# Node window narrowed from 128 to 96, with the per-chunk base and span test rewritten around min and max reductions

A Trainium2 kernel in raw Bass, reviewed for correctness before it was run.

## The reference

~~~python
import numpy as np
import jax
import jax.numpy as jnp
def _softmax(x, axis=-1):
    return jax.nn.softmax(x, axis=axis)
def _gelu(x):
    return jax.nn.gelu(x, approximate=True)
def _silu(x):
    return jax.nn.silu(x)
def _sigmoid(x):
    return jax.nn.sigmoid(x)
def _layernorm(x, axis=-1, eps=1e-05):
    m = jnp.mean(x, axis=axis, keepdims=True)
    v = jnp.var(x, axis=axis, keepdims=True)
    return (x - m) / jnp.sqrt(v + eps)
def _scatter_add(tgt, idx, src, axis=0):
    return tgt.at[idx].add(src)
def _segment_sum(src, seg, n):
    return jax.ops.segment_sum(src, seg, n)
kernel_name = 'mk_gnn_resnorm_d1_gnn_r8_8ea0ef'
def setup_inputs(seed: int=0):
    np.random.seed(seed)
    _w = jnp.asarray
    def _rec_inputs():
        import jax
        import jax.numpy as jnp
        _gk = jax.random.key(seed)
        x = -0.0001006 + 1 * jax.random.normal(jax.random.fold_in(_gk, 1), (6250, 96), jnp.float32)
        src = jax.random.randint(jax.random.fold_in(_gk, 2), (100000,), 0, 6250, jnp.int32)
        dst = jax.random.randint(jax.random.fold_in(_gk, 3), (100000,), 0, 6250, jnp.int32)
        _o = jnp.argsort(dst, stable=True)
        src = src[_o]
        dst = dst[_o]
        edge_attr_96 = 5.93493e-05 + 1.00006 * jax.random.normal(jax.random.fold_in(_gk, 11), (100000, 96), jnp.float32)
        return (x, src, dst, edge_attr_96)
    x, src, dst, edge_attr_96 = _rec_inputs()
    def _L0_gnn_setup():
        import jax, jax.numpy as jnp
        import numpy as np
        N_NODES = 6250
        N_EDGES = 100000
        NIN = 96
        NOUT = 96
        key = jax.random.key(seed)
        ks = jax.random.split(key, 10)
        s = 1.0 / np.sqrt(NIN)
        so = 1.0 / np.sqrt(NOUT)
        return {'x': jax.random.normal(ks[0], (N_NODES, NIN), dtype=jnp.float32), 'edge_index': jax.random.randint(ks[1], (2, N_EDGES), 0, N_NODES, dtype=jnp.int64), 'edge_attr': jax.random.normal(ks[2], (N_EDGES, NIN), dtype=jnp.float32), 'W_edge': jax.random.uniform(ks[3], (NIN, NIN), jnp.float32, -s, s), 'b_edge': jax.random.uniform(ks[4], (NIN,), jnp.float32, -s, s), 'eps': jnp.zeros((), dtype=jnp.float32), 'W1': jax.random.uniform(ks[5], (NOUT, NIN), jnp.float32, -s, s), 'b1': jax.random.uniform(ks[6], (NOUT,), jnp.float32, -s, s), 'W2': jax.random.uniform(ks[7], (NOUT, NOUT), jnp.float32, -so, so), 'b2': jax.random.uniform(ks[8], (NOUT,), jnp.float32, -so, so)}
    _L0_gnn_all = _L0_gnn_setup()
    _L0_gnn_in = {k: v for k, v in _L0_gnn_all.items() if k in ('W_edge', 'b_edge', 'eps', 'W1', 'b1', 'W2', 'b2')}
    del _L0_gnn_all
    return {'x': x, 'src': src, 'dst': dst, 'edge_attr_96': edge_attr_96, 'L0_gnn_W_edge': _L0_gnn_in['W_edge'], 'L0_gnn_b_edge': _L0_gnn_in['b_edge'], 'L0_gnn_eps': _L0_gnn_in['eps'], 'L0_gnn_W1': _L0_gnn_in['W1'], 'L0_gnn_b1': _L0_gnn_in['b1'], 'L0_gnn_W2': _L0_gnn_in['W2'], 'L0_gnn_b2': _L0_gnn_in['b2']}
def reference(x, src, dst, edge_attr_96, L0_gnn_W_edge, L0_gnn_b_edge, L0_gnn_eps, L0_gnn_W1, L0_gnn_b1, L0_gnn_W2, L0_gnn_b2):
    import jax
    import jax.numpy as jnp
    def _L0_gnn_ref(x, edge_index, edge_attr, W_edge, b_edge, eps, W1, b1, W2, b2):
        import jax, jax.numpy as jnp
        import numpy as np
        N_NODES = 6250
        N_EDGES = 100000
        NIN = 96
        NOUT = 96
        ea = edge_attr @ W_edge.T + b_edge
        src, dst = (edge_index[0], edge_index[1])
        msg = jax.nn.relu(x[src] + ea)
        aggr = jax.ops.segment_sum(msg, dst, num_segments=N_NODES)
        h = (1.0 + eps) * x + aggr
        h = jax.nn.relu(h @ W1.T + b1)
        return h @ W2.T + b2
    edge_index = jnp.stack([src, dst])
    x = _layernorm(x + _L0_gnn_ref(x, edge_index, edge_attr_96, L0_gnn_W_edge, L0_gnn_b_edge, L0_gnn_eps, L0_gnn_W1, L0_gnn_b1, L0_gnn_W2, L0_gnn_b2), axis=-1)
    return x
_drawn_inputs = setup_inputs
def setup_inputs(seed=0):
    import zlib
    import numpy as np
    out = dict(_drawn_inputs(seed))
    spreads = {}
    factors = {'L0_gnn_b1': 4.893}
    for name, (base, spread) in spreads.items():
        noise = np.random.default_rng([zlib.crc32(name.encode()), seed]).standard_normal(out[name].shape)
        drawn = base * np.exp(spread * noise) if base else spread * noise
        out[name] = jnp.asarray(drawn.astype(out[name].dtype))
    for name, factor in factors.items():
        out[name] = (out[name] * factor).astype(out[name].dtype)
    return out
~~~

## The kernel before

This version passed the check below.

~~~python
from contextlib import ExitStack
import concourse.bass as bass
from concourse import mybir
F32 = mybir.dt.float32
I32 = mybir.dt.int32
ALU = mybir.AluOpType
ACT = mybir.ActivationFunctionType
AX_X = mybir.AxisListType.X
P = 128
K = 8
HALF = 4
W = 128
SLOTS = 6
LN_EPS = 1e-5
def build_gnn(nc, x, src, dst, edge_attr, w_edge, b_edge, eps, w1, b1, w2, b2, out):
    N, F = x.shape
    E = src.shape[0]
    CHUNK = P * K
    FULL = E // CHUNK
    REST = E - FULL * CHUNK
    KL = 6
    PL = REST // KL
    CHUNKS = FULL + 1
    ROUNDS = FULL // SLOTS
    assert PL * KL == REST and PL <= P and PL % 16 == 0 and CHUNKS <= P
    NB = -(-N // W)
    XT = N // P
    XREST = N - P * XT
    XGROUPS = XT // HALF
    assert NB % 2 == 1 and CHUNKS % 2 == 0
    assert XGROUPS * HALF == XT and SLOTS % 2 == 0 and 3 <= SLOTS and ROUNDS * SLOTS <= FULL
    TAIL = N - W
    def shape_of(t):
        return (PL, KL) if isinstance(t, int) and t == CHUNKS - 1 else (P, K)
    def within(t, low, high):
        return not isinstance(t, int) or low <= t < high
    def since(v, low):
        return not isinstance(v, int) or v >= low
    def steps(eng, step, last):
        for t in range(SLOTS):
            step(t, t, 1)
        with eng.Fori(1, ROUNDS) as i:
            for s in range(SLOTS):
                step(i * SLOTS + s, s, i + 1)
        for t in range(ROUNDS * SLOTS, last):
            step(t, t % SLOTS, t // SLOTS + 1)
    def all_nodes(eng, node_pass, v0):
        node_pass(v0, 0, 0)
        node_pass(v0 + 1, 1, W)
        with eng.Fori(1, NB // 2) as q:
            for j in range(2):
                node_pass(q * 2 + (v0 + j), j, q * (2 * W) + j * W)
        node_pass(v0 + NB - 1, 0, TAIL)
    with ExitStack() as ctx:
        def sb(name, shape, dt=F32):
            return ctx.enter_context(nc.sbuf_tensor(name, shape, dt))
        def ps(name, shape=(P, 512)):
            return ctx.enter_context(nc.psum_tensor(name, list(shape), F32))
        def sem(name):
            return ctx.enter_context(nc.semaphore(name))
        src_idx = [sb(f"src_idx{s}", [P, K], I32) for s in range(SLOTS)]
        dst_idx = [sb(f"dst_idx{s}", [P, K], I32) for s in range(SLOTS)]
        attr = [sb(f"attr{s}", [P, K, F]) for s in range(SLOTS)]
        x_src = [sb(f"x_src{s}", [P, K, F]) for s in range(SLOTS)]
        attr_t = [sb(f"attr_t{h}", [F + 1, HALF * P]) for h in range(2)]
        msg = [sb(f"msg{m}", [P, K, F]) for m in range(2)]
        dst_f = sb("dst_f", [P, K])
        dst_rel = sb("dst_rel", [P, K])
        onehot = sb("onehot", [P, K, W])
        sums_t = sb("sums_t", [F, NB * W])
        x_rows = sb("x_rows", [P, XT, F])
        x_rest = sb("x_rest", [P, F])
        dst_rows = sb("dst_rows", [CHUNKS, CHUNK], I32)
        dst_off = sb("dst_off", [CHUNKS, CHUNK])
        first = sb("first", [CHUNKS, 1])
        first_wide = sb("first_wide", [CHUNKS, P])
        off_max = sb("off_max", [CHUNKS, 1])
        off_min = sb("off_min", [CHUNKS, 1])
        over = sb("over", [CHUNKS, 1])
        under = sb("under", [CHUNKS, 1])
        outside = sb("outside", [CHUNKS, 1])
        chunk_base = sb("chunk_base", [P, CHUNKS])
        chunk_base_i = sb("chunk_base_i", [1, CHUNKS], I32)
        base_steps = sb("base_steps", [1, CHUNKS + 1])
        widest = sb("widest", [1, 1])
        uncovered = sb("uncovered", [1, 1])
        spread_i = sb("spread_i", [1, 1], I32)
        uncovered_i = sb("uncovered_i", [1, 1], I32)
        window_base_i = sb("window_base_i", [P, NB], I32)
        window_base = sb("window_base", [P, NB])
        col_i = sb("col_i", [P, P], I32)
        row_i = sb("row_i", [P, 1], I32)
        ident = sb("ident", [P, P])
        ones = sb("ones", [P, 1])
        w_in = [sb(f"w_in{j}", [F, F]) for j in range(3)]
        w_edge_t = sb("w_edge_t", [F + 1, F])
        w1_t = sb("w1_t", [F, F])
        w2_t = sb("w2_t", [F + 1, F])
        b1_col = sb("b1_col", [F, 1])
        eps_col = sb("eps_col", [F, 1])
        eps1_col = sb("eps1_col", [F, 1])
        x_win = [sb(f"x_win{j}", [W, F]) for j in range(2)]
        hid_t = sb("hid_t", [F + 1, W])
        res = [sb(f"res{j}", [W, F]) for j in range(2)]
        stats = sb("stats", [W, 6])
        mean_var = [sb(f"mean_var{j}", [W, 2]) for j in range(2)]
        ln_eps = sb("ln_eps", [W, 1])
        std = [sb(f"std{j}", [W, 1]) for j in range(2)]
        rstd = [sb(f"rstd{j}", [W, 1]) for j in range(2)]
        y = [sb(f"y{j}", [W, F]) for j in range(2)]
        tp = [ps(f"tp{h}") for h in range(2)]
        ep = [ps(f"ep{h}") for h in range(2)]
        win = ps("win")
        hid = ps("hid")
        mlp = ps("mlp")
        col_f = ps("col_f", (P, P))
        src_loaded = [sem(f"src_loaded{s}") for s in range(SLOTS)]
        dst_loaded = [sem(f"dst_loaded{s}") for s in range(SLOTS)]
        attr_loaded = [sem(f"attr_loaded{s}") for s in range(SLOTS)]
        gathered = [sem(f"gathered{s}") for s in range(SLOTS)]
        sp_steps = sem("sp_steps")
        pool_steps = sem("pool_steps")
        act_steps = sem("act_steps")
        dve_steps = sem("dve_steps")
        pe_steps = sem("pe_steps")
        rows_loaded = sem("rows_loaded")
        weights_loaded = sem("weights_loaded")
        bias_loaded = sem("bias_loaded")
        x_loaded = sem("x_loaded")
        iotas_made = sem("iotas_made")
        consts = sem("consts")
        ident_made = sem("ident_made")
        checked = sem("checked")
        check_summed = sem("check_summed")
        check_ready = sem("check_ready")
        w_turned = sem("w_turned")
        w_ready = sem("w_ready")
        eps_ready = sem("eps_ready")
        x_turned = sem("x_turned")
        sums_begun = sem("sums_begun")
        turned = sem("turned")
        copied = sem("copied")
        projected = sem("projected")
        added = sem("added")
        relued = sem("relued")
        dst_taken = sem("dst_taken")
        rel_made = sem("rel_made")
        onehot_made = sem("onehot_made")
        window_summed = sem("window_summed")
        window_added = sem("window_added")
        x_win_loaded = [sem(f"x_win_loaded{j}") for j in range(2)]
        hid_done = sem("hid_done")
        hid_ready = sem("hid_ready")
        mlp_done = sem("mlp_done")
        res_ready = sem("res_ready")
        stats_made = sem("stats_made")
        mean_ready = sem("mean_ready")
        std_ready = sem("std_ready")
        rstd_ready = sem("rstd_ready")
        y_ready = sem("y_ready")
        stored = sem("stored")
        CHECKS = 4
        CONSTS = 8
        LAST_START = E - CHUNK
        BASES = slice(P, P + CHUNKS)
        block = ctx.enter_context(nc.Block())
        @block.sync
        def _(sp):
            def load(start, s, pc, kc):
                n = pc * kc
                sp.dma_start(src_idx[s][0:pc, 0:kc],
                             src[bass.ds(start, n)].rearrange("(p k) -> p k", k=kc)).then_inc(src_loaded[s], 16)
                sp.dma_start(dst_idx[s][0:pc, 0:kc],
                             dst[bass.ds(start, n)].rearrange("(p k) -> p k", k=kc)).then_inc(dst_loaded[s], 16)
                sp.dma_start(attr[s][0:pc, 0:kc, :],
                             edge_attr[bass.ds(start, n), :].rearrange("(p k) f -> p k f", k=kc)
                             ).then_inc(attr_loaded[s], 16)
            for s in range(SLOTS):
                load(s * CHUNK, s, P, K)
            with sp.Fori(1, ROUNDS) as i:
                for s in range(SLOTS):
                    start = sp.snap(i * (SLOTS * CHUNK) + s * CHUNK)
                    sp.wait_ge(gathered[s], i * (16 * K))
                    sp.sem_inc(sp_steps, 1)
                    sp.wait_ge(turned, i * (2 * SLOTS) + (2 * (s - SLOTS) + 2))
                    sp.sem_inc(sp_steps, 1)
                    sp.wait_ge(dst_taken, i * SLOTS + (s - SLOTS + 1))
                    sp.sem_inc(sp_steps, 1)
                    load(start, s, P, K)
            for t in range(ROUNDS * SLOTS, CHUNKS):
                s, u = t % SLOTS, t - SLOTS
                sp.wait_ge(gathered[s], 16 * K * (t // SLOTS))
                sp.wait_ge(turned, 2 * u + 2)
                sp.wait_ge(dst_taken, u + 1)
                load(t * CHUNK, s, *shape_of(t))
        @block.gpsimd
        def _(pool):
            nc.gpsimd.iota(col_i[:], pattern=[[1, P]], base=0, channel_multiplier=0).then_inc(iotas_made, 1)
            nc.gpsimd.iota(row_i[:], pattern=[[0, 1]], base=0, channel_multiplier=1).then_inc(iotas_made, 1)
            nc.gpsimd.iota(window_base_i[:], pattern=[[W, NB]], base=0, channel_multiplier=0).then_inc(iotas_made, 1)
            def gather(s, pc, kc):
                for k in range(kc):
                    nc.gpsimd.indirect_dma_start(
                        out=x_src[s][0:pc, k, :], out_offset=None, in_=x,
                        in_offset=bass.IndirectOffsetOnAxis(ap=src_idx[s][0:pc, k:k + 1], axis=0),
                    ).then_inc(gathered[s], 16)
            for s in range(SLOTS):
                pool.wait_ge(src_loaded[s], 16)
                gather(s, P, K)
            with pool.Fori(1, ROUNDS) as i:
                for s in range(SLOTS):
                    pool.wait_ge(added, i * (2 * SLOTS) + (2 * (s - SLOTS) + 2))
                    pool.wait_ge(src_loaded[s], i * 16 + 16)
                    pool.sem_inc(pool_steps, 1)
                    gather(s, P, K)
            for t in range(ROUNDS * SLOTS, CHUNKS):
                s = t % SLOTS
                pool.wait_ge(added, 2 * (t - SLOTS) + 2)
                pool.wait_ge(src_loaded[s], 16 * (t // SLOTS + 1))
                gather(s, *shape_of(t))
        @block.scalar
        def _(act):
            act.dma_start(dst_rows[0:FULL, :], dst[0:FULL * CHUNK].rearrange("(t e) -> t e", e=CHUNK)
                          ).then_inc(rows_loaded, 16)
            act.dma_start(dst_rows[FULL:CHUNKS, :], dst[LAST_START:E].rearrange("(t e) -> t e", e=CHUNK)
                          ).then_inc(rows_loaded, 16)
            for j, w in enumerate((w_edge, w1, w2)):
                act.dma_start(w_in[j][:], w).then_inc(weights_loaded, 16)
            act.dma_start(w_edge_t[F:F + 1, :], b_edge.rearrange("(a f) -> a f", a=1)).then_inc(bias_loaded, 16)
            act.dma_start(w2_t[F:F + 1, :], b2.rearrange("(a f) -> a f", a=1)).then_inc(bias_loaded, 16)
            act.dma_start(b1_col[:], b1.rearrange("(f a) -> f a", a=1)).then_inc(bias_loaded, 16)
            act.dma_start(eps_col[:], eps.rearrange("(a b) -> a b", a=1).to_broadcast([F, 1])
                          ).then_inc(bias_loaded, 16)
            act.dma_start(x_rows[:], x[0:P * XT, :].rearrange("(p j) f -> p j f", j=XT)).then_inc(x_loaded, 16)
            act.dma_start(x_rest[0:XREST, :], x[P * XT:N, :]).then_inc(x_loaded, 16)
            act.wait_ge(eps_ready, 1)
            by_tile = sums_t[:, 0:P * XT].rearrange("f (p j) -> f j p", j=XT)
            for g in range(XGROUPS + 1):
                act.wait_ge(x_turned, g + 1)
                if g < XGROUPS:
                    to = by_tile[:, g * HALF:g * HALF + HALF, :]
                    of = tp[g % 2][0:F, :].rearrange("f (j p) -> f j p", p=P)
                else:
                    to, of = sums_t[:, P * XT:N], tp[g % 2][0:F, 0:XREST]
                nc.scalar.activation(to, of, ACT.Copy, scale=eps1_col[:, 0:1]).then_inc(sums_begun, 1)
            def copy_half(t, h):
                pc, kc = shape_of(t)
                n = min(kc - h * HALF, HALF)
                act.wait_ge(turned, 2 * t + (h + 1))
                if within(t, 1, CHUNKS):
                    act.wait_ge(projected, 2 * t + (h - 1))
                nc.scalar.activation(
                    attr_t[h][0:F, :].rearrange("f (k p) -> f k p", p=P)[:, 0:n, 0:pc],
                    tp[h][0:F, :].rearrange("f (k p) -> f k p", p=P)[:, 0:n, 0:pc],
                    ACT.Copy).then_inc(copied, 1)
            def relu_half(t, s, h):
                pc, kc = shape_of(t)
                half = msg[s % 2][0:pc, h * HALF:min(kc, h * HALF + HALF), :]
                act.wait_ge(added, 2 * t + (h + 1))
                nc.scalar.activation(half, half, ACT.Relu).then_inc(relued, 1)
            def hidden(v):
                act.wait_ge(hid_done, v + 1)
                if since(v, 1):
                    act.wait_ge(mlp_done, v + 0)
                nc.scalar.activation(hid_t[0:F, :], hid[0:F, 0:W], ACT.Relu, bias=b1_col[:, 0:1]
                                     ).then_inc(hid_ready, 1)
            def root(v, j):
                act.wait_ge(mean_ready, v + 1)
                nc.scalar.activation(std[j][:], mean_var[j][:, 1:2], ACT.Sqrt, bias=ln_eps[:, 0:1]
                                     ).then_inc(std_ready, 1)
            def load_x(v, j, node):
                if since(v, 2):
                    act.wait_ge(res_ready, v - 1)
                    act.sem_inc(act_steps, 1)
                act.dma_start(x_win[j][:], x[bass.ds(node, W), :]).then_inc(x_win_loaded[j], 16)
            def store(v, j, node):
                act.wait_ge(y_ready, v + 1)
                act.sem_inc(act_steps, 1)
                if since(v, 1):
                    act.wait_ge(stored, v * 16)
                    act.sem_inc(act_steps, 1)
                act.dma_start(out[bass.ds(node, W), :], y[j][:]).then_inc(stored, 16)
            def base(v):
                return act.value_load(chunk_base_i[0:1, bass.ds(v, 1)], min_val=0, max_val=TAIL)
            def one_window(t, s, uses):
                if within(t, 3, CHUNKS + 3):
                    root(t - 3, (s - 3) % 2)
                if within(t, 2, CHUNKS + 2):
                    hidden(t - 2)
                if within(t, 0, CHUNKS):
                    copy_half(t, 0)
                    copy_half(t, 1)
                if within(t, 1, CHUNKS + 1):
                    relu_half(t - 1, (s - 1) % SLOTS, 0)
                    relu_half(t - 1, (s - 1) % SLOTS, 1)
                    load_x(t - 1, (s - 1) % 2, base(t - 1))
                if within(t, 3, CHUNKS + 3):
                    store(t - 3, (s - 3) % 2, base(t - 3))
            def all_windows(t, s, uses):
                if within(t, 0, CHUNKS):
                    copy_half(t, 0)
                    copy_half(t, 1)
                if within(t, 1, CHUNKS + 1):
                    relu_half(t - 1, (s - 1) % SLOTS, 0)
                    relu_half(t - 1, (s - 1) % SLOTS, 1)
            def node_pass(v, j, node):
                load_x(v, j, node)
                hidden(v)
                root(v, j)
                store(v, j, node)
            act.wait_ge(check_ready, CHECKS)
            spread = act.value_load(spread_i[0:1, 0:1], min_val=0, max_val=2 * CHUNKS)
            missing = act.value_load(uncovered_i[0:1, 0:1], min_val=0, max_val=3)
            with act.If(spread == 0):
                steps(act, one_window, CHUNKS + 3)
                with act.If(missing != 0):
                    all_nodes(act, node_pass, CHUNKS)
                    act.wait_ge(stored, 16 * (CHUNKS + NB))
                    act.sem_inc(act_steps, 1)
                act.wait_ge(stored, 16 * CHUNKS)
                act.sem_inc(act_steps, 1)
            with act.Else():
                steps(act, all_windows, CHUNKS + 1)
                all_nodes(act, node_pass, 0)
                act.wait_ge(stored, 16 * NB)
                act.sem_inc(act_steps, 1)
        @block.vector
        def _(dve):
            nc.vector.memset(ones[:], 1.0).then_inc(consts, 1)
            nc.vector.memset(ln_eps[:], LN_EPS).then_inc(consts, 1)
            for a in (attr_t[0], attr_t[1], hid_t):
                nc.vector.memset(a[F:F + 1, :], 1.0).then_inc(consts, 1)
            if NB * W > N:
                nc.vector.memset(sums_t[:, N:NB * W], 0.0).then_inc(consts, 1)
            dve.wait_ge(iotas_made, 3)
            nc.vector.tensor_tensor(ident[:], col_i[:], row_i[:].to_broadcast([P, P]),
                                    ALU.is_equal).then_inc(ident_made, 1)
            nc.vector.tensor_copy(col_f[:], col_i[:]).then_inc(consts, 1)
            nc.vector.tensor_copy(window_base[:], window_base_i[:]).then_inc(consts, 1)
            dve.wait_ge(rows_loaded, 32)
            nc.vector.tensor_scalar(first[:], dst_rows[:, 0:1], float(TAIL), None, ALU.min).then_inc(checked, 1)
            dve.wait_ge(checked, 1)
            nc.vector.tensor_copy(first_wide[:], first[:].to_broadcast([CHUNKS, P])).then_inc(checked, 1)
            nc.vector.tensor_scalar(dst_off[:], dst_rows[:], first[:], None, ALU.subtract).then_inc(checked, 1)
            dve.wait_ge(checked, 3)
            nc.vector.tensor_reduce(off_max[:], dst_off[:], AX_X, ALU.max).then_inc(checked, 1)
            nc.vector.tensor_reduce(off_min[:], dst_off[:], AX_X, ALU.min).then_inc(checked, 1)
            dve.wait_ge(checked, 5)
            nc.vector.tensor_scalar(over[:], off_max[:], float(W - 1), None, ALU.is_gt).then_inc(checked, 1)
            nc.vector.tensor_scalar(under[:], off_min[:], 0.0, None, ALU.is_lt).then_inc(checked, 1)
            dve.wait_ge(checked, 7)
            nc.vector.tensor_tensor(outside[:], over[:], under[:], ALU.add).then_inc(checked, 1)
            dve.wait_ge(check_summed, 1)
            nc.vector.tensor_copy(spread_i[:], win[0:1, 0:1]).then_inc(check_ready, 1)
            nc.vector.tensor_copy(chunk_base_i[:], win[0:1, BASES]).then_inc(check_ready, 1)
            nc.vector.tensor_copy(chunk_base[:], win[:, BASES]).then_inc(check_ready, 1)
            dve.wait_ge(check_ready, 3)
            nc.vector.tensor_tensor(base_steps[:, 1:CHUNKS], chunk_base[0:1, 1:CHUNKS],
                                    chunk_base[0:1, 0:CHUNKS - 1], ALU.subtract).then_inc(checked, 1)
            nc.vector.tensor_scalar(base_steps[:, 0:1], chunk_base[0:1, 0:1], float(W), None,
                                    ALU.add).then_inc(checked, 1)
            nc.vector.tensor_scalar(base_steps[:, CHUNKS:CHUNKS + 1], chunk_base[0:1, CHUNKS - 1:CHUNKS],
                                    -1.0, float(TAIL + W), ALU.mult, ALU.add).then_inc(checked, 1)
            dve.wait_ge(checked, 11)
            nc.vector.tensor_reduce(widest[:], base_steps[:], AX_X, ALU.max).then_inc(checked, 1)
            dve.wait_ge(checked, 12)
            nc.vector.tensor_scalar(uncovered_i[:], widest[:], float(W), None, ALU.is_gt).then_inc(check_ready, 1)
            dve.wait_ge(bias_loaded, 64)
            nc.vector.tensor_scalar(eps1_col[:], eps_col[:], 1.0, None, ALU.add).then_inc(eps_ready, 1)
            dve.wait_ge(w_turned, 3)
            for j, w_t in enumerate((w_edge_t, w1_t, w2_t)):
                nc.vector.tensor_copy(w_t[0:F, :], ep[0][0:F, j * P:j * P + F]).then_inc(w_ready, 1)
            def add_half(t, s, h):
                pc, kc = shape_of(t)
                k0, k1 = h * HALF, min(kc, h * HALF + HALF)
                dve.wait_ge(projected, 2 * t + (h + 1))
                nc.vector.tensor_tensor(msg[s % 2][0:pc, k0:k1, :],
                                        ep[h][0:pc, 0:(k1 - k0) * F].rearrange("p (k f) -> p k f", f=F),
                                        x_src[s][0:pc, k0:k1, :], ALU.add).then_inc(added, 1)
            def take_dst(t, s, uses, base, to):
                pc, kc = shape_of(t)
                dve.wait_ge(dst_loaded[s], uses * 16)
                nc.vector.tensor_scalar(to[0:pc, 0:kc], dst_idx[s][0:pc, 0:kc], base[0:pc, :], None,
                                        ALU.subtract).then_inc(dst_taken, 1)
            def make_onehot(t):
                pc, kc = shape_of(t)
                nc.vector.tensor_tensor(onehot[0:pc, 0:kc, :],
                                        col_f[0:pc, :].unsqueeze(1).to_broadcast([pc, kc, W]),
                                        dst_rel[0:pc, 0:kc].unsqueeze(2).to_broadcast([pc, kc, W]),
                                        ALU.is_equal).then_inc(onehot_made, 1)
            def add_window(node):
                nc.vector.tensor_tensor(sums_t[:, bass.ds(node, W)], sums_t[:, bass.ds(node, W)],
                                        win[0:F, 0:W], ALU.add).then_inc(window_added, 1)
            def add_chunk(t, s, uses, windows):
                pc, kc = shape_of(t)
                dve.wait_ge(gathered[s], uses * (16 * K) - 16 * (K - kc))
                if within(t, 2, CHUNKS):
                    dve.wait_ge(window_summed, t * windows - windows)
                add_half(t, s, 0)
                add_half(t, s, 1)
            def residual(v, j):
                dve.wait_ge(mlp_done, v + 1)
                dve.wait_ge(x_win_loaded[j], v * 8 + (16 - 8 * j))
                if since(v, 2):
                    dve.wait_ge(y_ready, v - 1)
                nc.vector.tensor_tensor(res[j][:], mlp[:, 0:F], x_win[j][:], ALU.add).then_inc(res_ready, 1)
                dve.wait_ge(res_ready, v + 1)
                if since(v, 1):
                    dve.wait_ge(mean_ready, v + 0)
                nc.vector.bn_stats(stats[:], res[j][:]).then_inc(stats_made, 1)
                dve.wait_ge(stats_made, v + 1)
                dve.sem_inc(dve_steps, 1)
                nc.vector.bn_aggr(mean_var[j][:], stats[:]).then_inc(mean_ready, 1)
            def norm(v, j):
                dve.wait_ge(std_ready, v + 1)
                nc.vector.reciprocal(rstd[j][:], std[j][:]).then_inc(rstd_ready, 1)
                dve.wait_ge(rstd_ready, v + 1)
                if since(v, 2):
                    dve.wait_ge(stored, v * 16 - 16)
                nc.vector.tensor_scalar(y[j][:], res[j][:], mean_var[j][:, 0:1], rstd[j][:, 0:1],
                                        ALU.subtract, ALU.mult).then_inc(y_ready, 1)
            def one_window(t, s, uses):
                before = within(t, 1, CHUNKS + 1)
                if before:
                    node = dve.value_load(chunk_base_i[0:1, bass.ds(t - 1, 1)], min_val=0, max_val=TAIL)
                if within(t, 3, CHUNKS + 3):
                    norm(t - 3, (s - 3) % 2)
                if before:
                    take_dst(t - 1, (s - 1) % SLOTS, uses if s else uses - 1,
                             chunk_base[:, bass.ds(t - 1, 1)], dst_rel)
                    if within(t, 2, CHUNKS + 1):
                        dve.wait_ge(window_summed, t - 1)
                    dve.wait_ge(dst_taken, t + 0)
                    make_onehot(t - 1)
                if within(t, 0, CHUNKS):
                    add_chunk(t, s, uses, 1)
                if before:
                    dve.wait_ge(window_summed, t + 0)
                    if within(t, 2, CHUNKS + 1):
                        dve.wait_ge(window_added, t - 1)
                    add_window(node)
                if within(t, 2, CHUNKS + 2):
                    residual(t - 2, (s - 2) % 2)
            def all_windows(t, s, uses):
                before = within(t, 1, CHUNKS + 1)
                if before:
                    take_dst(t - 1, (s - 1) % SLOTS, uses if s else uses - 1, window_base[:, 0:1], dst_f)
                if within(t, 0, CHUNKS):
                    add_chunk(t, s, uses, NB)
                if before:
                    with dve.Fori(0, NB) as w:
                        dve.wait_ge(dst_taken, t + 0)
                        n = (t - 1) * NB + w
                        pc, kc = shape_of(t - 1)
                        nc.vector.tensor_scalar(dst_rel[0:pc, 0:kc], dst_f[0:pc, 0:kc],
                                                window_base[0:pc, bass.ds(w, 1)], None,
                                                ALU.subtract).then_inc(rel_made, 1)
                        dve.wait_ge(rel_made, n + 1)
                        make_onehot(t - 1)
                        dve.wait_ge(window_summed, n + 1)
                        add_window(w * W)
            def node_pass(v, j, node):
                residual(v, j)
                norm(v, j)
            dve.wait_ge(sums_begun, XGROUPS + 1)
            dve.wait_ge(check_ready, CHECKS)
            spread = dve.value_load(spread_i[0:1, 0:1], min_val=0, max_val=2 * CHUNKS)
            missing = dve.value_load(uncovered_i[0:1, 0:1], min_val=0, max_val=3)
            with dve.If(spread == 0):
                steps(dve, one_window, CHUNKS + 3)
                with dve.If(missing != 0):
                    all_nodes(dve, node_pass, CHUNKS)
                dve.wait_ge(y_ready, CHUNKS)
                dve.sem_inc(dve_steps, 1)
            with dve.Else():
                steps(dve, all_windows, CHUNKS + 1)
                all_nodes(dve, node_pass, 0)
        @block.tensor
        def _(pe):
            pe.wait_ge(ident_made, 1)
            pe.wait_ge(weights_loaded, 48)
            for j in range(3):
                nc.tensor.transpose(ep[0][0:F, j * P:j * P + F], w_in[j][:], ident[0:F, 0:F]).then_inc(w_turned, 1)
            pe.wait_ge(consts, CONSTS)
            pe.wait_ge(checked, 8)
            nc.tensor.matmul(win[0:1, 0:1], outside[:], ones[0:CHUNKS, :], start=True, stop=True)
            nc.tensor.matmul(win[:, BASES], first_wide[:], ident[0:CHUNKS, 0:CHUNKS],
                             start=True, stop=True).then_inc(check_summed, 1)
            pe.wait_ge(x_loaded, 32)
            for g in range(XGROUPS + 1):
                if g >= 2:
                    pe.wait_ge(sums_begun, g - 1)
                if g < XGROUPS:
                    for j in range(HALF):
                        last = nc.tensor.transpose(tp[g % 2][0:F, j * P:j * P + P], x_rows[:, g * HALF + j, :],
                                                   ident[:])
                else:
                    last = nc.tensor.transpose(tp[g % 2][0:F, 0:XREST], x_rest[0:XREST, :],
                                               ident[0:XREST, 0:XREST])
                last.then_inc(x_turned, 1)
            pe.wait_ge(sums_begun, XGROUPS + 1)
            pe.wait_ge(w_ready, 3)
            pe.wait_ge(bias_loaded, 64)
            def messages(t, s, uses):
                pc, kc = shape_of(t)
                pe.wait_ge(attr_loaded[s], uses * 16)
                for h in range(2):
                    if within(t, 1, CHUNKS):
                        pe.wait_ge(copied, 2 * t + (h - 1))
                    for k in range(h * HALF, min(kc, h * HALF + HALF)):
                        c = (k - h * HALF) * P
                        last = nc.tensor.transpose(tp[h][0:F, c:c + pc], attr[s][0:pc, k, :], ident[0:pc, 0:pc])
                    last.then_inc(turned, 1)
                for h in range(2):
                    pe.wait_ge(copied, 2 * t + (h + 1))
                    if within(t, 1, CHUNKS):
                        pe.wait_ge(added, 2 * t + (h - 1))
                    for k in range(h * HALF, min(kc, h * HALF + HALF)):
                        j = k - h * HALF
                        last = nc.tensor.matmul(ep[h][0:pc, j * F:j * F + F], attr_t[h][:, j * P:j * P + pc],
                                                w_edge_t[:], start=True, stop=True)
                    last.then_inc(projected, 1)
            def sum_window(t, s):
                pc, kc = shape_of(t)
                for k in range(kc):
                    last = nc.tensor.matmul(win[0:F, 0:W], msg[s % 2][0:pc, k, :], onehot[0:pc, k, :],
                                            start=(k == 0), stop=(k == kc - 1))
                last.then_inc(window_summed, 1)
            def hidden(v, node):
                if since(v, 1):
                    pe.wait_ge(hid_ready, v + 0)
                nc.tensor.matmul(hid[0:F, 0:W], w1_t[:], sums_t[:, bass.ds(node, W)],
                                 start=True, stop=True).then_inc(hid_done, 1)
            def output(v):
                pe.wait_ge(hid_ready, v + 1)
                if since(v, 1):
                    pe.wait_ge(res_ready, v + 0)
                nc.tensor.matmul(mlp[:, 0:F], hid_t[:], w2_t[:], start=True, stop=True).then_inc(mlp_done, 1)
            def one_window(t, s, uses):
                if within(t, 2, CHUNKS + 2):
                    node = pe.value_load(chunk_base_i[0:1, bass.ds(t - 2, 1)], min_val=0, max_val=TAIL)
                    pe.wait_ge(window_added, t - 1)
                    hidden(t - 2, node)
                if within(t, 0, CHUNKS):
                    messages(t, s, uses)
                if within(t, 1, CHUNKS + 1):
                    pe.wait_ge(relued, 2 * t)
                    if within(t, 2, CHUNKS + 1):
                        pe.wait_ge(window_added, t - 1)
                    pe.wait_ge(onehot_made, t + 0)
                    sum_window(t - 1, (s - 1) % SLOTS)
                if within(t, 2, CHUNKS + 2):
                    output(t - 2)
            def all_windows(t, s, uses):
                if within(t, 0, CHUNKS):
                    messages(t, s, uses)
                if within(t, 1, CHUNKS + 1):
                    with pe.Fori(0, NB) as w:
                        pe.wait_ge(relued, 2 * t)
                        pe.wait_ge(onehot_made, (t - 1) * NB + w + 1)
                        sum_window(t - 1, (s - 1) % SLOTS)
            def node_pass(v, j, node):
                hidden(v, node)
                output(v)
            pe.wait_ge(check_ready, CHECKS)
            spread = pe.value_load(spread_i[0:1, 0:1], min_val=0, max_val=2 * CHUNKS)
            missing = pe.value_load(uncovered_i[0:1, 0:1], min_val=0, max_val=3)
            with pe.If(spread == 0):
                steps(pe, one_window, CHUNKS + 3)
                with pe.If(missing != 0):
                    all_nodes(pe, node_pass, CHUNKS)
                pe.wait_ge(mlp_done, CHUNKS)
                pe.sem_inc(pe_steps, 1)
            with pe.Else():
                steps(pe, all_windows, CHUNKS + 1)
                pe.wait_ge(window_added, CHUNKS * NB)
                all_nodes(pe, node_pass, 0)
_INS = ["x", "src", "dst", "edge_attr_96", "L0_gnn_W_edge", "L0_gnn_b_edge", "L0_gnn_eps",
        "L0_gnn_W1", "L0_gnn_b1", "L0_gnn_W2", "L0_gnn_b2"]
def kernel(**inputs):
    import numpy as np
    import concourse.bacc as bacc
    from concourse import mybir as mb
    from concourse.bass_utils import run_bass_kernel_spmd
    nc = bacc.Bacc("TRN2", target_bir_lowering=False, num_devices=1)
    arrays, args = {}, []
    for name in _INS:
        a = np.ascontiguousarray(inputs[name])
        arrays["in_" + name] = a
        args.append(nc.dram_tensor("in_" + name, a.shape, mb.dt.from_np(a.dtype), kind="ExternalInput").ap())
    out = nc.dram_tensor("out", arrays["in_x"].shape, F32, kind="ExternalOutput").ap()
    build_gnn(nc, *args, out)
    r = run_bass_kernel_spmd(nc, [arrays], core_ids=[0])
    return r.results[0]["out"]
~~~

## The change

The change shrinks the node window from 128 to 96 columns, so the one-hot build, the window matmul, the MLP pass, the layer norm and the output store all handle fewer nodes per chunk. The window base of a chunk is now the minimum of its destinations, clamped to the last legal start, and one comparison of the maximum against that base decides whether the chunk fits. This replaces the full-width offset buffer and the two separate over and under tests. The all-node pass is generalised so that the number of windows may be even.

~~~diff
--- before.py
+++ after.py
@@ -8,9 +8,9 @@
 AX_X = mybir.AxisListType.X
 P = 128
 K = 8
 HALF = 4
-W = 128
+W = 96
 SLOTS = 6
 LN_EPS = 1e-5
 def build_gnn(nc, x, src, dst, edge_attr, w_edge, b_edge, eps, w1, b1, w2, b2, out):
     N, F = x.shape
@@ -26,9 +26,10 @@
     NB = -(-N // W)
     XT = N // P
     XREST = N - P * XT
     XGROUPS = XT // HALF
-    assert NB % 2 == 1 and CHUNKS % 2 == 0
+    PAIRS = (NB - 1) // 2
+    assert CHUNKS % 2 == 0
     assert XGROUPS * HALF == XT and SLOTS % 2 == 0 and 3 <= SLOTS and ROUNDS * SLOTS <= FULL
     TAIL = N - W
     def shape_of(t):
         return (PL, KL) if isinstance(t, int) and t == CHUNKS - 1 else (P, K)
@@ -46,12 +47,13 @@
             step(t, t % SLOTS, t // SLOTS + 1)
     def all_nodes(eng, node_pass, v0):
         node_pass(v0, 0, 0)
         node_pass(v0 + 1, 1, W)
-        with eng.Fori(1, NB // 2) as q:
+        with eng.Fori(1, PAIRS) as q:
             for j in range(2):
                 node_pass(q * 2 + (v0 + j), j, q * (2 * W) + j * W)
-        node_pass(v0 + NB - 1, 0, TAIL)
+        for w in range(2 * PAIRS, NB):
+            node_pass(v0 + w, w % 2, min(w * W, TAIL))
     with ExitStack() as ctx:
         def sb(name, shape, dt=F32):
             return ctx.enter_context(nc.sbuf_tensor(name, shape, dt))
         def ps(name, shape=(P, 512)):
@@ -70,15 +72,12 @@
         sums_t = sb("sums_t", [F, NB * W])
         x_rows = sb("x_rows", [P, XT, F])
         x_rest = sb("x_rest", [P, F])
         dst_rows = sb("dst_rows", [CHUNKS, CHUNK], I32)
-        dst_off = sb("dst_off", [CHUNKS, CHUNK])
-        first = sb("first", [CHUNKS, 1])
-        first_wide = sb("first_wide", [CHUNKS, P])
-        off_max = sb("off_max", [CHUNKS, 1])
-        off_min = sb("off_min", [CHUNKS, 1])
-        over = sb("over", [CHUNKS, 1])
-        under = sb("under", [CHUNKS, 1])
+        lowest = sb("lowest", [CHUNKS, 1])
+        highest = sb("highest", [CHUNKS, 1])
+        base_wide = sb("base_wide", [CHUNKS, P])
+        span = sb("span", [CHUNKS, 1])
         outside = sb("outside", [CHUNKS, 1])
         chunk_base = sb("chunk_base", [P, CHUNKS])
         chunk_base_i = sb("chunk_base_i", [1, CHUNKS], I32)
         base_steps = sb("base_steps", [1, CHUNKS + 1])
@@ -308,9 +307,9 @@
                 hidden(v)
                 root(v, j)
                 store(v, j, node)
             act.wait_ge(check_ready, CHECKS)
-            spread = act.value_load(spread_i[0:1, 0:1], min_val=0, max_val=2 * CHUNKS)
+            spread = act.value_load(spread_i[0:1, 0:1], min_val=0, max_val=CHUNKS)
             missing = act.value_load(uncovered_i[0:1, 0:1], min_val=0, max_val=3)
             with act.If(spread == 0):
                 steps(act, one_window, CHUNKS + 3)
                 with act.If(missing != 0):
@@ -337,20 +336,17 @@
                                     ALU.is_equal).then_inc(ident_made, 1)
             nc.vector.tensor_copy(col_f[:], col_i[:]).then_inc(consts, 1)
             nc.vector.tensor_copy(window_base[:], window_base_i[:]).then_inc(consts, 1)
             dve.wait_ge(rows_loaded, 32)
-            nc.vector.tensor_scalar(first[:], dst_rows[:, 0:1], float(TAIL), None, ALU.min).then_inc(checked, 1)
-            dve.wait_ge(checked, 1)
-            nc.vector.tensor_copy(first_wide[:], first[:].to_broadcast([CHUNKS, P])).then_inc(checked, 1)
-            nc.vector.tensor_scalar(dst_off[:], dst_rows[:], first[:], None, ALU.subtract).then_inc(checked, 1)
+            nc.vector.tensor_reduce(lowest[:], dst_rows[:], AX_X, ALU.min).then_inc(checked, 1)
+            nc.vector.tensor_reduce(highest[:], dst_rows[:], AX_X, ALU.max).then_inc(checked, 1)
+            dve.wait_ge(checked, 2)
+            nc.vector.tensor_scalar(base_wide[:], lowest[:].to_broadcast([CHUNKS, P]), float(TAIL), None,
+                                    ALU.min).then_inc(checked, 1)
             dve.wait_ge(checked, 3)
-            nc.vector.tensor_reduce(off_max[:], dst_off[:], AX_X, ALU.max).then_inc(checked, 1)
-            nc.vector.tensor_reduce(off_min[:], dst_off[:], AX_X, ALU.min).then_inc(checked, 1)
-            dve.wait_ge(checked, 5)
-            nc.vector.tensor_scalar(over[:], off_max[:], float(W - 1), None, ALU.is_gt).then_inc(checked, 1)
-            nc.vector.tensor_scalar(under[:], off_min[:], 0.0, None, ALU.is_lt).then_inc(checked, 1)
-            dve.wait_ge(checked, 7)
-            nc.vector.tensor_tensor(outside[:], over[:], under[:], ALU.add).then_inc(checked, 1)
+            nc.vector.tensor_tensor(span[:], highest[:], base_wide[:, 0:1], ALU.subtract).then_inc(checked, 1)
+            dve.wait_ge(checked, 4)
+            nc.vector.tensor_scalar(outside[:], span[:], float(W - 1), None, ALU.is_gt).then_inc(checked, 1)
             dve.wait_ge(check_summed, 1)
             nc.vector.tensor_copy(spread_i[:], win[0:1, 0:1]).then_inc(check_ready, 1)
             nc.vector.tensor_copy(chunk_base_i[:], win[0:1, BASES]).then_inc(check_ready, 1)
             nc.vector.tensor_copy(chunk_base[:], win[:, BASES]).then_inc(check_ready, 1)
@@ -360,11 +356,11 @@
             nc.vector.tensor_scalar(base_steps[:, 0:1], chunk_base[0:1, 0:1], float(W), None,
                                     ALU.add).then_inc(checked, 1)
             nc.vector.tensor_scalar(base_steps[:, CHUNKS:CHUNKS + 1], chunk_base[0:1, CHUNKS - 1:CHUNKS],
                                     -1.0, float(TAIL + W), ALU.mult, ALU.add).then_inc(checked, 1)
-            dve.wait_ge(checked, 11)
+            dve.wait_ge(checked, 8)
             nc.vector.tensor_reduce(widest[:], base_steps[:], AX_X, ALU.max).then_inc(checked, 1)
-            dve.wait_ge(checked, 12)
+            dve.wait_ge(checked, 9)
             nc.vector.tensor_scalar(uncovered_i[:], widest[:], float(W), None, ALU.is_gt).then_inc(check_ready, 1)
             dve.wait_ge(bias_loaded, 64)
             nc.vector.tensor_scalar(eps1_col[:], eps_col[:], 1.0, None, ALU.add).then_inc(eps_ready, 1)
             dve.wait_ge(w_turned, 3)
@@ -384,9 +380,9 @@
                                         ALU.subtract).then_inc(dst_taken, 1)
             def make_onehot(t):
                 pc, kc = shape_of(t)
                 nc.vector.tensor_tensor(onehot[0:pc, 0:kc, :],
-                                        col_f[0:pc, :].unsqueeze(1).to_broadcast([pc, kc, W]),
+                                        col_f[0:pc, 0:W].unsqueeze(1).to_broadcast([pc, kc, W]),
                                         dst_rel[0:pc, 0:kc].unsqueeze(2).to_broadcast([pc, kc, W]),
                                         ALU.is_equal).then_inc(onehot_made, 1)
             def add_window(node):
                 nc.vector.tensor_tensor(sums_t[:, bass.ds(node, W)], sums_t[:, bass.ds(node, W)],
@@ -402,9 +398,9 @@
                 dve.wait_ge(mlp_done, v + 1)
                 dve.wait_ge(x_win_loaded[j], v * 8 + (16 - 8 * j))
                 if since(v, 2):
                     dve.wait_ge(y_ready, v - 1)
-                nc.vector.tensor_tensor(res[j][:], mlp[:, 0:F], x_win[j][:], ALU.add).then_inc(res_ready, 1)
+                nc.vector.tensor_tensor(res[j][:], mlp[0:W, 0:F], x_win[j][:], ALU.add).then_inc(res_ready, 1)
                 dve.wait_ge(res_ready, v + 1)
                 if since(v, 1):
                     dve.wait_ge(mean_ready, v + 0)
                 nc.vector.bn_stats(stats[:], res[j][:]).then_inc(stats_made, 1)
@@ -463,9 +459,9 @@
                 residual(v, j)
                 norm(v, j)
             dve.wait_ge(sums_begun, XGROUPS + 1)
             dve.wait_ge(check_ready, CHECKS)
-            spread = dve.value_load(spread_i[0:1, 0:1], min_val=0, max_val=2 * CHUNKS)
+            spread = dve.value_load(spread_i[0:1, 0:1], min_val=0, max_val=CHUNKS)
             missing = dve.value_load(uncovered_i[0:1, 0:1], min_val=0, max_val=3)
             with dve.If(spread == 0):
                 steps(dve, one_window, CHUNKS + 3)
                 with dve.If(missing != 0):
@@ -481,11 +477,11 @@
             pe.wait_ge(weights_loaded, 48)
             for j in range(3):
                 nc.tensor.transpose(ep[0][0:F, j * P:j * P + F], w_in[j][:], ident[0:F, 0:F]).then_inc(w_turned, 1)
             pe.wait_ge(consts, CONSTS)
-            pe.wait_ge(checked, 8)
+            pe.wait_ge(checked, 5)
             nc.tensor.matmul(win[0:1, 0:1], outside[:], ones[0:CHUNKS, :], start=True, stop=True)
-            nc.tensor.matmul(win[:, BASES], first_wide[:], ident[0:CHUNKS, 0:CHUNKS],
+            nc.tensor.matmul(win[:, BASES], base_wide[:], ident[0:CHUNKS, 0:CHUNKS],
                              start=True, stop=True).then_inc(check_summed, 1)
             pe.wait_ge(x_loaded, 32)
             for g in range(XGROUPS + 1):
                 if g >= 2:
@@ -534,9 +530,9 @@
             def output(v):
                 pe.wait_ge(hid_ready, v + 1)
                 if since(v, 1):
                     pe.wait_ge(res_ready, v + 0)
-                nc.tensor.matmul(mlp[:, 0:F], hid_t[:], w2_t[:], start=True, stop=True).then_inc(mlp_done, 1)
+                nc.tensor.matmul(mlp[0:W, 0:F], hid_t[:], w2_t[:], start=True, stop=True).then_inc(mlp_done, 1)
             def one_window(t, s, uses):
                 if within(t, 2, CHUNKS + 2):
                     node = pe.value_load(chunk_base_i[0:1, bass.ds(t - 2, 1)], min_val=0, max_val=TAIL)
                     pe.wait_ge(window_added, t - 1)
@@ -562,9 +558,9 @@
             def node_pass(v, j, node):
                 hidden(v, node)
                 output(v)
             pe.wait_ge(check_ready, CHECKS)
-            spread = pe.value_load(spread_i[0:1, 0:1], min_val=0, max_val=2 * CHUNKS)
+            spread = pe.value_load(spread_i[0:1, 0:1], min_val=0, max_val=CHUNKS)
             missing = pe.value_load(uncovered_i[0:1, 0:1], min_val=0, max_val=3)
             with pe.If(spread == 0):
                 steps(pe, one_window, CHUNKS + 3)
                 with pe.If(missing != 0):
~~~

## The check

The check is the build for the chip, then a run in the instruction-level simulator with its race detector on. The run must end, and the outputs must be finite and agree with the reference within bounds. The ways it can end:

A. it passes
B. a data race: two accesses to the same memory (SBUF, PSUM or DRAM) that nothing orders, a PSUM bank conflict among them
C. a semaphore race: a wait that different increments can meet, or an increment or clear that is not ordered with a wait and can change what the wait sees
D. deadlock or hang: instructions wait on each other for ever, whether the build finds the cycle, the simulator stops, or the run times out
E. NaN or inf turns up in an output or on the way
F. wrong values: finite, but they differ from the reference by more than the check allows
G. a read of memory that was never written or still holds another tile's data, or an access out of bounds
H. the build refuses the kernel: no space, an operand or instruction that the hardware rules do not allow, or a check of the builder such as low-precision accumulation
I. the chip stops the program with an error

## The review, before the run

Constants: N=6250, E=100000, CHUNK=1024, FULL=97, REST=672 (112 x 6), CHUNKS=98, ROUNDS=16. With W=96, NB=66, TAIL=6154 and PAIRS=32.

**Semaphore `checked`.** The new chain increments for `lowest` (1), `highest` (2), `base_wide` (3), `span` (4) and `outside` (5).
- The vector waits are 2 before `base_wide`, 3 before `span` and 4 before `outside`, so every same-engine read follows its producer's completion.
- The tensor engine waits `pe.wait_ge(checked, 5)`, which covers both `outside` and `base_wide`.
- The three `base_steps` writes come after `check_summed` and bring the count to 8, and `widest` makes 9. The waits are 8 and 9, so the renumbering is exact.
- `CONSTS = 8` still holds, because NB*W=6336 > N keeps the `sums_t` tail memset. `CHECKS` stays 4.

**Which path runs.** Edges are sorted, with about 16 per node. A chunk spans about 64 nodes, with a deviation of about 2.
- `span > 95` would need 1024 edges over more than 96 nodes, where about 1536 are expected, so `spread` is 0.
- Base steps are about 64, below 96.
- The last row holds the last 1024 edges. Its lowest node is about 6186, so the clamp gives 6154 = TAIL.
- The first base is 0 unless node 0 has no edge, and `missing` covers that case.

**Overlapping windows.** Neighbouring windows share about 32 nodes, where they shared 64 before.
- `hidden(t-2)` reads `sums_t` after `pe.wait_ge(window_added, t - 1)`.
- The next `add_window` needs `window_summed` from `sum_window(t-1)`, which the tensor engine issues after `hidden(t-2)`, so the two stay ordered.
- Stores are serialised by `act.wait_ge(stored, v * 16)`. The last window covering a node comes no earlier than its last contributing chunk, so the final store is complete.

**Shapes at 96.**
- `hid_t` is [97, 96], so the output matmul yields 96 partitions. It is now written to `mlp[0:W, 0:F]` and read from the same slice.
- `col_f[0:pc, 0:W]` matches the one-hot broadcast.
- `x_win`, `res`, `stats`, `mean_var`, `ln_eps`, `std`, `rstd` and `y` are all declared with W.
- `win[0:F, 0:W]` stays clear of `BASES` (128:226), and those columns are consumed before any window matmul.
- The `by_tile` view of `sums_t[:, 0:P * XT]`, `sums_t[:, P * XT:N]` and the memset of 6250:6336 together initialise the whole buffer.
- The largest slice ends are TAIL+96=6250 for node windows and 65*96+96=6336 for `w * W`. Both are in bounds.

**`all_nodes` with even NB.** Windows 0 and 1 are explicit, and q=1..31 covers 2..63. The new loop does 64 (start 6144, j=0) and 65 (start min(6240, 6154)=6154, j=1). v0 is 0 or 98, both even, so j matches the parity of v. `v * 8 + (16 - 8 * j)` therefore still gives whole multiples of 16. The total is NB passes, as the final `stored` waits expect.

**PSUM and space.** The bank count is unchanged at eight. The first matmul into `win` has no increment, but the second follows it in order on the same engine. Its `start` clears only written-bits, not data, as the Trainium skill page "PSUM — Partial Sum Buffer" says, so `win[0:1, 0:1]` survives. SBUF use falls, since `dst_off` is gone and `onehot` is smaller.

**Numerics.** All indices are below 2^24, so the fp32 min, max, subtraction and identity matmul are exact. The message, MLP and norm arithmetic is untouched.

**Least trusted place.** `nc.vector.tensor_reduce(lowest[:], dst_rows[:], AX_X, ALU.min)` reduces int32 into fp32, whereas the old reductions read fp32. The Trainium skill page "VectorE: DVE Perf Modes" describes integer operands as converted to fp32. Min and max accumulate nothing, and the output is fp32, so a refusal is unlikely. The `tensor_scalar` that reads a step-0 broadcast resembles the old `tensor_copy` of the same form.

Chances: A 91%, B 2%, C 1%, D 1%, E 0.5%, F 1.5%, G 1%, H 1.5%, I 0.5%.

Forecast: A

## The result

The version passed the check.

## Which parts matter

Each of these was run through the same check:

- the change without its part at lines 364 to 388 (from `dve.wait_ge(checked, 11)`) of the kernel before: was refused by the build ("AssertionError: Failed to broadcast [[128, 128], [1, 1], [1, 128]] to [128, 8, 96] /   line 466, in _: steps(dve, one_window, CHUNKS + 3) /   line 42, in steps: step(t, t, 1)")

## Why

**One-hot operand.** `onehot` is declared `[P, K, W]`, so at W=96 the comparison must broadcast to `[pc, kc, 96]`. `col_f` is still `(P, P)`, and the new `col_f[0:pc, 0:W].unsqueeze(1)` cuts it to 96 columns. The run without lines 364 to 388 decides this place. With the old full-width `col_f`, the build stopped with "Failed to broadcast [[128, 128], [1, 1], [1, 128]] to [128, 8, 96]".

**Count of `checked`.** That left-out part also held the two renumbered waits, but the build stopped before they could act, so their effect is not run.
- Counted by hand, `lowest`, `highest`, `base_wide`, `span` and `outside` give 5. The three `base_steps` writes give 8, and `widest` gives 9.
- `dve.wait_ge(checked, 8)` and `dve.wait_ge(checked, 9)` match.
- A kept `dve.wait_ge(checked, 11)` stands before the `widest` reduction. Only 8 increments precede it, and only the vector queue adds to `checked`, so it would never be met (not run).
- On the tensor engine, `pe.wait_ge(checked, 5)` covers both matmul operands, `outside` and `base_wide`. A kept 8 would hang (not run): the three increments after `outside` follow the vector's `check_summed` wait, and `check_summed` comes from the second matmul behind that wait.

**Base and span.** The base is `lowest` clamped to TAIL=6154, and `span` is `highest` minus that base.
- The largest node is 6249, and 6249-6154=95 is not above `float(W - 1)`, so a clamped last chunk is accepted.
- The end step is -6154+6154+96=96, which is not above W. The first step is 0+96=96 if node 0 has an edge.
- A test written with "greater or equal" would turn these exact fits into fallbacks.

**Overlapping windows in `sums_t`.** The tensor engine issues `hidden(t-2)` before `sum_window(t-1)` within a step, and matmuls complete in order. The next `add_window` waits for `window_summed`, so it cannot overwrite columns still being read. Before `hidden`, `pe.wait_ge(window_added, t - 1)` guarantees the previous sum. Narrowing W changes none of these counts on the single-window path.

**MLP shapes.** `hid_t` is `[F + 1, W]`, so the product has 96 rows. Writer and reader both use `mlp[0:W, 0:F]`, matching `x_win` and `res`. Leaving either at `mlp[:, 0:F]` would pair 128 partitions with 96 (not run).

**Even window count.** NB=66 would fail the old `assert NB % 2 == 1`. PAIRS is 32, so the loop covers windows 2 to 63 and the new tail does 64 and 65.
- `w % 2` keeps buffer parity equal to the parity of v, since v0 is 0 or 98.
- For v=163, j=1 the load wait is 163*8+8=1312, which is 82 loads of 16. That is what the odd passes 1 to 163 supply.
- `min(w * W, TAIL)` turns 6240 into 6154, so the read of `x` and the write of `out` end at 6250.

**What the evidence leaves open.** With about 16 edges per node, a chunk spans about 64 nodes, so `spread` and `missing` are both expected to be 0. By that estimate the pass exercises `one_window`. The `all_nodes` code and the `Else` branch were built, but nothing shown says that they were executed. Their correctness rests on reading alone: the counts above cover `all_nodes`, and none were made here for the waits in `all_windows`. No run separates the min and max reductions or the `mlp` slices.

## On a chip

No chip run is shown. The Trainium skill page "PSUM — Partial Sum Buffer" says that two engines in one bank and quadrant at once raise an error on the chip; in the code `mlp` and `win` pass between the tensor and vector engines only under semaphore waits, and the fallback branches, which the drawn input probably does not enter, would also need inputs that reach them.

## The review in hindsight

The forecast was right. Two steps carried it: the recount of `checked` to 5, 8 and 9 against every wait, and the shape pass that noted "`col_f[0:pc, 0:W]` matches the one-hot broadcast". The left-out run confirmed that the second is essential, because the full-width operand is refused by the build.

The place named as least trusted, the int32 input to `tensor_reduce` with an fp32 output, was accepted by the build, and the run that includes it passed.

One gap is real but did not affect the result. The review worked out that `spread` is 0 and that `missing` needs an unusual input. It did not draw the consequence that a pass then says little about `all_nodes` and `all_windows`. Its argument for windows 64 and 65 stands on counting alone.

## What to carry to other kernels

When a tile-width constant shrinks, look for every operand whose size came from another constant that merely had the same value. Here `col_f` was sized by P and had to be cut to W, and the build refused the version without the cut. When steps leave a chain counted by one semaphore, recount its waits on every engine that reads it. Work out which branch the test input takes, because a pass says little about the others.
